# A change to a kernel

A Trainium2 kernel in raw Bass. Each change is traced through the code before it is run; then its result is given, and at the end why.

## The inputs

From the reference program:

~~~python
kernel_name = 'mk_adj_preln_d2_adj_r2_287347'
_drawn_inputs = setup_inputs
def setup_inputs(seed: int=0):
    np.random.seed(seed)
    _w = jnp.asarray
    def _rec_inputs():
        import jax
        import jax.numpy as jnp
        _gk = jax.random.key(seed)
        x = -0.0005207 + 1.001 * jax.random.normal(jax.random.fold_in(_gk, 1), (4096, 128), jnp.float32)
        _w = (1.0 + jnp.arange(4096, dtype=jnp.float32)) ** (-0.5)
        _w = _w / _w.mean()
        _pij = jnp.clip(0.000488281 * _w[:, None] * _w[None, :], 0.0, 1.0)
        _a = jax.random.uniform(jax.random.fold_in(_gk, 2), (4096, 4096)) < _pij
        _af = _a.astype(jnp.float32)
        adj = _af
        return (x, adj)
    x, adj = _rec_inputs()
    def _L0_gnn_setup():
        import jax, jax.numpy as jnp
        import numpy as np
        NEG_INF = -9000000000000000.0
        NEG_SLOPE = 0.2
        key = jax.random.key(seed)
        k1, k2, k3, k4 = jax.random.split(key, 4)
        N, d_in, d_out = (4096, 128, 128)
        x = jax.random.normal(k1, (N, d_in), dtype=jnp.float32)
        adj = jax.random.randint(k2, (N, N), 0, 2).astype(jnp.float32)
        W = jax.random.normal(k3, (d_in, d_out), dtype=jnp.float32) * (1.0 / np.sqrt(d_in))
        a = jax.random.normal(k4, (2 * d_out,), dtype=jnp.float32) * (1.0 / np.sqrt(2 * d_out))
        return {'x': x, 'adj': adj, 'W': W, 'a': a}
    _L0_gnn_all = _L0_gnn_setup()
    _L0_gnn_in = {k: v for k, v in _L0_gnn_all.items() if k in ('W', 'a')}
    del _L0_gnn_all
    def _L1_gnn_setup():
        import jax, jax.numpy as jnp
        import numpy as np
        N = 4096
        D = 128
        CUTOFF = 1.0
        MU = 1.0
        SIGMA = 0.5
        def sensitivity(r, mu, sigma):
            return jnp.exp(-(1.0 / r - 1.0 / mu) ** 2 / (2.0 * sigma * sigma))
        key = jax.random.key(seed)
        k_z, k_d, k_w = jax.random.split(key, 3)
        z = jax.random.normal(k_z, (N, D), dtype=jnp.float32)
        dist_matrix = jax.random.uniform(k_d, (N, N), dtype=jnp.float32) * 2.0 + 0.05
        W = jax.random.normal(k_w, (D, D), dtype=jnp.float32)
        B = jnp.zeros((D,), dtype=jnp.float32)
        return {'z': z, 'dist_matrix': dist_matrix, 'W': W, 'B': B}
    _L1_gnn_all = _L1_gnn_setup()
    _L1_gnn_in = {k: v for k, v in _L1_gnn_all.items() if k in ('W', 'B')}
    del _L1_gnn_all
    return {'x': x, 'adj': adj, 'L0_gnn_W': _L0_gnn_in['W'], 'L0_gnn_a': _L0_gnn_in['a'], 'L1_gnn_W': _L1_gnn_in['W'], 'L1_gnn_B': _L1_gnn_in['B']}
def setup_inputs(seed=0):
    import zlib
    import numpy as np
    out = dict(_drawn_inputs(seed))
    spreads = {'L1_gnn_B': (0.0, 0.1)}
    factors = {}
    for name, (base, spread) in spreads.items():
        noise = np.random.default_rng([zlib.crc32(name.encode()), seed]).standard_normal(out[name].shape)
        drawn = base * np.exp(spread * noise) if base else spread * noise
        out[name] = jnp.asarray(drawn.astype(out[name].dtype))
    for name, factor in factors.items():
        out[name] = (out[name] * factor).astype(out[name].dtype)
    return out
~~~

## The kernel

This version passes the check below. Parts that the changes do not touch are left out, as marked.

~~~python
import concourse.bass as bass
from concourse import mybir
from contextlib import ExitStack
REDUCE_MAX = bass.bass_isa.ReduceOp.max
N, D, P = 4096, 128, 128
NB = N // P
SG = 4
HR = N // SG
KB = HR // P
CC = 4
CW = N // CC
HK = 4
CHUNKS = SG * CC * 2
AR = 6
BW = 512
E1 = D + 1
QA, AA, ONE, WH, SS, DD, TW = 0, 1, 2, 3, 131, 132, 133
GW, AQ, GQ = E1 + 1, 0, 1
# ... lines 19 to 23 left out
G1_STEPS = 6
RECIPROCAL_MAX = 1.0e18
TINY = 1.0e-30
EPS = 1e-5
SLOPE = 0.2
RANGE = 20.0
MASKED = -3.0e38
BELOW_ONE = 1.0 - 2.0 ** -24
EDGE = 4096.0
TAKEN = -1.0
SKIPPED = 8192.0
GE = 8
RING_GROUPS = 4
LANES = 16
STEPS = SG * CC
# ... lines 39 to 44 stand in the diff
    for i in range(1, n):
        at = int((low + (high - low) * i / n) ** 2) // 8 * 8
        if all(abs(at - b) >= 16 for b in bounds):
            bounds.add(at)
    bounds = sorted(bounds)
    return [(lo // BW, lo % BW, lo % BW + hi - lo) for lo, hi in zip(bounds, bounds[1:])]
SEGMENTS = [segments(n) for n in (21, 14, 11, 10)]
def chunk(i):
    s = i // (2 * CC)
    first = 1 if s == 0 else s
    return s, (first + i % (2 * CC) // 2) % CC, i % 2
def is_diagonal(i):
    s, c, _ = chunk(i)
    return s == c
def column_step(s):
    return next(n for n in range(CC * s, CC * s + CC) if chunk(2 * n)[1] == 0)
PIECES = [((0, 1, 2, 3), 32, 16, 32, 4), ((4, 5, 6, 7), 24, 16, 16, 4), ((8, 9, 10, 11), 24, 8, 32, 4),
# ... lines 62 to 65 left out
LANE_SLOTS = [own for _, _, own, _, _ in PIECES]
LANE_GROUPS = [own // GE for own in LANE_SLOTS]
REST = [slots - own for _, slots, own, _, _ in PIECES]
SHARED_SLOTS = [shared for _, _, _, shared, _ in PIECES]
SHARED_ROUNDS = [(LEFT if n == HANDED else shared) // 8 for n, shared in enumerate(SHARED_SLOTS)]
SET_LANES = [lanes for _, _, _, _, lanes in PIECES]
SHARES = [n for n, shared in enumerate(SHARED_SLOTS) if shared]
# ... lines 73 to 75 left out
PIECE_OF_GROUP = [n for n, own in enumerate(LANE_GROUPS) for _ in range(own + (n in SHARES))]
SUPER_OF_GROUP = [SUPER_OF_PIECE[n] for n in PIECE_OF_GROUP]
IS_SHARED = [g == FIRST_GROUP[n] + LANE_GROUPS[n] for g, n in enumerate(PIECE_OF_GROUP)]
ROWS_OF_GROUP = [TURNS[n] if IS_SHARED[g] else GE for g, n in enumerate(PIECE_OF_GROUP)]
LAST_TURNS = ROWS_OF_GROUP[-1]
MAX_LANE = max(LANE_SLOTS)
MAX_SLOTS = max(slots for _, slots, _, _, _ in PIECES)
OL = 8
# ... lines 84 to 86 left out
def piece_segments(n):
    s = SUPER_OF_PIECE[n]
    columns = {chunk(2 * step)[1] for step in PIECES[n][0]}
    return [x for x in SEGMENTS[s] if x[0] // 2 in columns]
NCAND = max(len(piece_segments(n)) for n in range(len(PIECES))) * 8
DVE_CHECKED = [0, 1, 2, 4, 6, 10, 11, 14, 18, 20, 22, 26, 28]
ACT_CHECKED = [i for i in range(CHUNKS) if i not in DVE_CHECKED]
CLEARED = 6
CLEANED = [i for i in range(CHUNKS) if is_diagonal(i) and i != CLEARED]
# ... lines 96 to 118 left out
OWN_WEIGHTS_AT = {8: 0, 17: 1, 22: 2, CHUNKS: 3}
ADD_OWN_AT = {13: 0, 21: 1, 29: 2}
def gnn_program(nc, x, adj, w0, a0, w1, b1, out):
# ... lines 122 to 124 left out
    adj_chunks = adj.rearrange("(s h k p) (c n) -> s c h p k n", s=SG, h=2, k=HK, p=P, n=CW)
# ... lines 126 to 132 left out
    with ctx:
        def sb(name, shape, dt=fp32):
            return ctx.enter_context(nc.sbuf_tensor(name, shape, dt))
        def sem(name):
            return ctx.enter_context(nc.semaphore(name))
        ring = sb("adj_ring", [P, AR, HK * CW])
        x_sb = sb("x_sb", [P, NB, D])
# ... lines 140 to 152 left out
        summed = sb("summed", [P, KB, E1])
# ... lines 154 to 160 left out
        code_w = sb("code_w", [P, N // BW, P], bf16)
        codes = sb("codes", [P, BW], bf16)
# ... lines 163 to 190 left out
        index = sb("index", [P, 3, MAX_LANE], i32)
# ... lines 192 to 220 left out
        rden = sb("rden", [P, KB])
# ... lines 222 to 227 left out
        ring_hi = ring[:, :, :].bitcast(bf16).rearrange("p r (n two) -> p r n two", two=2)[:, :, :, 1]
# ... lines 229 to 231 left out
        hub_rows = hub_w[:, 0, :, :].rearrange("p b i -> p (b i)")[:, 0:E1]
# ... lines 233 to 236 left out
        g_adj, g_score, g_weight, g_wT = (ring[:, n, :] for n in range(4))
        row = ring[:, 4, :]
        g_diag_d = ring[:, 5, 0:GB * P]
# ... lines 240 to 260 left out
        s_by_oct = general_mem[:, NB * 32:NB * 32 + KB * KB * OL]
        def hn_block(b):
            return general_mem[:, b % 16 * D:(b % 16 + 1) * D]
        def diagonal_of(i):
            slot = ring[:, i % AR, :]
            return bass.AP(slot.tensor, slot.offset + i % 2 * HK * P, [list(slot.ap[0]), [CW + P, HK], [1, P]])
        bank = [ctx.enter_context(nc.psum_tensor(f"bank{n}", [P, 512], fp32)) for n in range(8)]
        def col_weights(s):
            return hub_w[:, :, :, :].rearrange("p a b i -> p (a b) i") if s == 2 else col_w[:, :, :]
        def word_bank(step, half):
            return bank[2 * (step % 2) + half]
        def acc_bank(s, n):
            return bank[n if s == SG - 1 else 4 + n]
        def acc_of(s, t):
            return acc_bank(s, t // 3)[:, t % 3 * E1:(t % 3 + 1) * E1]
        w_loaded, a_loaded, hub_whe_loaded = sem("w_loaded"), sem("a_loaded"), sem("hub_whe_loaded")
        aq_set, rows_scaled, rows_scaled_v = (sem(n) for n in ("aq_set", "rows_scaled", "rows_scaled_v"))
        x_loaded = [sem(f"x_loaded{o}") for o in range(XO)]
        adj_ready = [sem(f"adj_ready{c}") for c in range(AR)]
        small_set, ident_set, mask_step, masks_set, code_set, tail_set = (
            sem(n) for n in ("small_set", "ident_set", "mask_step", "masks_set", "code_set", "tail_set"))
        w0T_done, w0T_copied, wa_done, wa_copied = (
            sem(n) for n in ("w0T_done", "w0T_copied", "wa_done", "wa_copied"))
        stats_set, moments_set, std_set, rstd_set, shift_set, hn_done, hT_done, hT_copied = (
            sem(n) for n in ("stats_set", "moments_set", "std_set", "rstd_set", "shift_set", "hn_done", "hT_done", "hT_copied"))
        whe_done, whe_copied = sem("whe_done"), sem("whe_copied")
        ends_step, ends_reduced, dmax_set, end_max_set, a_set, qa_set, sd_set, pair_done, self_set = (
            sem(n) for n in ("ends_step", "ends_reduced", "dmax_set", "end_max_set", "a_set", "qa_set", "sd_set",
# ... lines 289 to 296 stand in the diff
        col_turned, hub_square_clear, col_w_set, col_added = (
            sem(n) for n in ("col_turned", "hub_square_clear", "col_w_set", "col_added"))
        picked, removed, full_seen, placed_set, words_done, decode_step, index_set, bits_set, table_stored = (
            sem(n) for n in ("picked", "removed", "full_seen", "placed_set", "words_done", "decode_step", "index_set", "bits_set",
                             "table_stored"))
        gathered = [sem(f"gathered{g}") for g in range(RING_GROUPS)]
        last_gathered = [sem(f"last_gathered{e}") for e in range(LAST_TURNS)]
        part_weighed = sem("part_weighed")
        weight_step, spread_set, scattered, acc_read, epilogue_step, stored = (
            sem(n) for n in ("weight_step", "spread_set", "scattered", "acc_read", "epilogue_step",
                             "stored"))
        part_spread, part_scattered, part_inverse, part_finished, own_w_set, own_added = (
            sem(n) for n in ("part_spread", "part_scattered", "part_inverse", "part_finished", "own_w_set", "own_added"))
        shared_set, s_by_quad_set, oct_set, s_by_oct_set, quads_done, r_quad_set, merged, shared_cand_set, shared_picked, shared_removed = (
            sem(n) for n in ("shared_set", "s_by_quad_set", "oct_set", "s_by_oct_set", "quads_done", "r_quad_set", "merged", "shared_cand_set",
                             "shared_picked", "shared_removed"))
        shared_placed_set, shared_seen, shared_done, shared_step, shared_index_set, shared_on_set = (
            sem(n) for n in ("shared_placed_set", "shared_seen", "shared_done", "shared_step", "shared_index_set",
                             "shared_on_set"))
        judged, bad_reduced, flag_set = (sem(n) for n in ("judged", "bad_reduced", "flag_set"))
        g_x, g_w1, g_b1, g_ones, g_loaded, g_diag, g_drow, g_drow_set = (
            sem(n) for n in ("g_x", "g_w1", "g_b1", "g_ones", "g_loaded", "g_diag", "g_drow", "g_drow_set"))
        g0_vec, g0_exp, g0_tr, g0_ev, g0_mm, g0_std, g0_h2tr, g0_h2T, g0_msg = (
            sem(n) for n in ("g0_vec", "g0_exp", "g0_tr", "g0_ev", "g0_mm", "g0_std", "g0_h2tr",
                             "g0_h2T", "g0_msg"))
        g1_loaded, g1_vec, g1_act, g1_tr, g1_ev, g1_mm, g1_row_free = (
            sem(n) for n in ("g1_loaded", "g1_vec", "g1_act", "g1_tr", "g1_ev", "g1_mm", "g1_row_free"))
        def gathered_upto(g):
            return 16 * sum(ROWS_OF_GROUP[m] for m in range(g % RING_GROUPS, g + 1, RING_GROUPS))
        block = ctx.enter_context(nc.Block())
        @block.sync
# ... lines 328 to 335 stand in the diff
            for o in range(XO):
                sp.dma_start(x_sb[:, o * BPO:(o + 1) * BPO, :], x_octants[o // 2, o % 2]).then_inc(x_loaded[o], 16)
            for i in range(AR):
                load_chunk(i)
            for i in range(AR, CHUNKS):
                old = i - AR
                sp.wait_ge(packed, old + 1)
                if chunk(old)[1] == 0:
                    sp.wait_ge(col_turned, 2 * chunk(old)[0] + chunk(old)[2] + 1)
                if chunk(old)[0] == 0 and chunk(old)[2] == 0:
                    sp.wait_ge(hub_turned, old + 2)
                if old in DVE_CHECKED:
                    sp.wait_ge(checked_v, DVE_CHECKED.index(old) + 1)
                else:
                    sp.wait_ge(checked_a, ACT_CHECKED.index(old) + 1)
# ... lines 351 to 353 left out
            for n, (lo, hi) in enumerate(LAST_PARTS):
                sp.wait_ge(part_finished, n + 1)
                sp.dma_start(out_supers[SG - 1][:, lo:hi, :],
                             x_sb[:, (SG - 1) * KB + lo:(SG - 1) * KB + hi, :]).then_inc(stored, 16)
            sp.wait_ge(flag_set, 1)
            general = sp.value_load(flag[0:1, 0:1])
            with sp.If(general != 0):
                sp.wait_ge(stored, 16 * STORES)
                for o in range(XO):
                    sp.dma_start(x_sb[:, o * BPO:(o + 1) * BPO, :], x_octants[o // 2, o % 2]).then_inc(g_x, 16)
                sp.dma_start(w1_sb, w1).then_inc(g_w1, 16)
                sp.dma_start(b1_sb, b1.partition_broadcast(P)).then_inc(g_b1, 16)
                def load_row_tile(sup, k):
                    if not (isinstance(sup, int) and sup + k == 0):
                        sp.wait_ge(g0_vec, G0_STEPS * (sup * KB + k - 1) + 1)
                    sp.dma_start(g_adj, adj_tiles[sup, k]).then_inc(g_loaded, 16)
                def store_and_load(sup, k, before):
                    sp.wait_ge(g1_vec, G1_STEPS * (sup * KB + k))
                    sp.dma_start(out_tiles[before], g_out).then_inc(g1_row_free, 16)
                    sp.dma_start(g_adj, adj_tiles[sup, k]).then_inc(g1_loaded, 16)
                for k in range(KB):
                    load_row_tile(0, k)
                with sp.Fori(1, SG) as sup:
                    for k in range(KB):
                        load_row_tile(sup, k)
                sp.nop().then_inc(g1_row_free, 16)
                sp.wait_ge(g0_vec, G0_STEPS * (NB - 1) + 1)
                sp.dma_start(g_adj, adj_tiles[0, 0]).then_inc(g1_loaded, 16)
                for k in range(1, KB):
                    store_and_load(0, k, (0, k - 1))
                with sp.Fori(1, SG) as sup:
# ... lines 385 to 387 left out
                sp.wait_ge(g1_vec, G1_STEPS * NB)
                sp.dma_start(out_tiles[SG - 1, KB - 1], g_out).then_inc(g1_row_free, 16)
                sp.wait_ge(g1_row_free, 16 * (NB + 1))
            sp.wait_ge(stored, 16 * STORES)
        @block.gpsimd
        def _(pool):
# ... lines 394 to 397 left out
            nc.gpsimd.tensor_scalar(offdiag[:, :], ident[:, :], -1.0, 1.0, ALU.mult, ALU.add).then_inc(code_set, 1)
# ... lines 399 to 414 left out
            for b in range(N // BW):
                nc.gpsimd.memset(code_w[64:128, b, :], float(BW * b // 64)).then_inc(code_set, 1)
            pool.wait_ge(code_set, KB + 6 + N // BW)
# ... lines 418 to 430 left out
            def scale_rows(s):
                blocks = slice(s * KB, (s + 1) * KB)
                nc.gpsimd.tensor_tensor(scaled[:, blocks, GQ:GQ + E1], whe[:, blocks, ONE:ONE + E1],
                                        whe[:, blocks, QA:QA + 1].broadcast_to([P, KB, E1]),
# ... lines 435 to 449 left out
            for g in range(GROUPS):
                n = PIECE_OF_GROUP[g]
                if IS_SHARED[g]:
                    pool.wait_ge(shared_index_set, SHARES.index(n) + 1)
# ... lines 454 to 457 left out
                for t in range(ROWS_OF_GROUP[g]):
                    at = (g - FIRST_GROUP[n]) * GE + t
                    row_of = shared_index[:, SHARES.index(n) % 2, t:t + 1] if IS_SHARED[g] else index[:, n % 3, at:at + 1]
# ... lines 461 to 468 left out
            pool.wait_ge(checked_v, NVC)
# ... lines 470 to 475 left out
            pool.wait_ge(checked_a, NAC)
            nc.gpsimd.tensor_scalar(excess[:, :], sizes[:, :], 2.0, None, ALU.mult).then_inc(judged, 1)
            pool.wait_ge(judged, 4)
            nc.gpsimd.tensor_tensor(excess[:, :], excess[:, :], signs[:, :], ALU.add).then_inc(judged, 1)
# ... lines 480 to 483 left out
        def _(pe):
# ... lines 485 to 508 left out
            def turn_hub(i):
                if i:
                    pe.wait_ge(hub_kept, i)
                if i == CLEARED:
                    pe.wait_ge(diag_cleared, 1)
                columns = ring_hi[:, i % AR, 0:CW].rearrange("p (m b) -> p b m", b=KB)
                for half in range(2):
                    for b in range(4):
                        last = nc.tensor.matmul(bank[4 + half][:, b * P:(b + 1) * P], columns[:, 4 * half + b, :],
                                                ident_bf[:, :], start=True, stop=True, skip_group_check=True)
                    last.then_inc(hub_turned, 1)
            def turn_columns(i):
                s, c, h = chunk(i)
                to = bank[6] if s == 0 else bank[7]
# ... lines 523 to 532 left out
                for k in range(HK):
                    if s + h + k:
                        last = nc.tensor.matmul(to[:, k * P:(k + 1) * P], ring_hi[:, i % AR, k * CW:k * CW + P],
                                                ident_bf[:, :], start=True, stop=True, skip_group_check=True)
                last.then_inc(col_turned, 1)
            def pack(i):
                s, c, h = chunk(i)
                step = i // 2
                pe.wait_ge(adj_ready[i % AR], (i // AR + 1) * 16)
                if i == 0:
                    pe.wait_ge(code_set, KB + 6 + N // BW)
                if i == CLEARED:
                    pe.wait_ge(diag_cleared, 1)
                if i in CLEANED:
                    pe.wait_ge(diag_clean, CLEANED.index(i) + 1)
# ... lines 548 to 553 stand in the diff
                        nc.tensor.matmul(to[:, :], code_w[:, 2 * c + half, :], codes[:, :], start=True, stop=False,
                                         skip_group_check=True)
                    for k in ks:
                        row_at = k % HK * CW + half * BW
                        own = k * P - half * BW
                        if i in CLEANED and 0 <= own < BW:
                            parts = [(0, own), (own + P, BW)]
                            nc.tensor.matmul(to[:, own:own + P], pack_w[:, k, :], clean[:, i % 2, k % HK, :],
                                             start=False, stop=(k == KB - 1), skip_group_check=True)
                        else:
                            parts = [(0, BW)]
                        for lo, hi in parts:
                            if hi > lo:
# ... lines 567 to 572 stand in the diff
                pe.wait_ge(s_by_bit_set, 1)
                nc.tensor.matmul(bank[6][:, 0:NB * KB], lane_j, s_by_bit, start=True,
                                 stop=True).then_inc(s_slots_done, 1)
            def row_scores(s, half):
                if s == 0:
                    to = bank[4 + half]
                elif s == 1:
                    pe.wait_ge(col_w_set, 2)
                    to = bank[5 + half]
                else:
                    if half:
                        pe.wait_ge(r_rows_set, 2 * s + 1)
                    elif s == 2:
                        pe.wait_ge(shared_on_set, 2)
                    else:
                        pe.wait_ge(col_w_set, 6)
                    to = bank[7]
                for b in range(4):
                    nb = KB * s + 4 * half + b
                    last = nc.tensor.transpose(to[:, b * P:(b + 1) * P], whe[:, nb, SS:SS + 1].broadcast_to([P, P]),
                                               ident[:, :])
                last.then_inc(r_rows_done, 1)
            def hub_group(m):
# ... lines 596 to 598 left out
                for b in range(4):
                    last = nc.tensor.matmul(bank[7][:, 0:E1], hub_w[:, m % 2, b, :],
                                            whe[:, 4 * HUB_ORDER[m] + b, ONE:ONE + E1],
                                            start=(m + b == 0), stop=(m + b == XO + 2))
                last.then_inc(hub_added, 1)
            def place(n):
                to = bank[4] if n == 0 else bank[7]
# ... lines 606 to 616 left out
                own, sets = (own_oct, LANES) if SET_LANES[n] == OL else (own_lane, 32)
                for q in range(SET_LANES[n]):
                    at = MERGE_COL + q * REST[n]
                    last = nc.tensor.matmul(to[0:sets, at:at + REST[n]], own[:, q, :],
# ... lines 621 to 623 left out
                if LANE_GROUPS[n]:
                    pe.wait_ge(placed_set, n + 1)
                    for g in range(LANE_GROUPS[n]):
                        last = nc.tensor.matmul(to[:, g * GE:(g + 1) * GE], placed[:, g, :], turn_of_p[:, :],
                                                start=True, stop=True, skip_group_check=True)
                    last.then_inc(words_done, 1)
            def place_shared(n):
                to = bank[4] if n == 0 else bank[7]
                if LANE_GROUPS[n]:
                    pe.wait_ge(bits_set, n + 1)
                pe.wait_ge(shared_placed_set, SHARES.index(n) + 1)
# ... lines 635 to 638 left out
                nc.tensor.matmul(to[:, SHARED_COL:SHARED_COL + TURNS[n]], words, turns, start=True, stop=True, skip_group_check=True).then_inc(shared_done, 1)
# ... lines 640 to 656 left out
            def add_columns(s):
# ... lines 658 to 664 left out
                elif s < SG - 1:
                    pe.wait_ge(acc_read, s)
                weights = col_weights(s)
                for t in range(KB):
                    if s == SG - 1 and t in (0, 6):
                        pe.wait_ge(scanned, 2 * (STEPS - 1) + t // 6)
                    last = nc.tensor.matmul(acc_of(s, t), weights[:, t, :], hub_whe[:, GQ:GQ + E1], start=(t % 3 == 0),
                                            stop=True, skip_group_check=True)
                last.then_inc(col_added, 1)
            def add_own(s):
                pe.wait_ge(own_w_set, s + 1)
                for t in range(KB):
                    last = nc.tensor.matmul(acc_of(s, t), own_w[:, t, :], whe[:, s * KB + t, ONE:ONE + E1], start=False,
                                            stop=True, skip_group_check=True)
                last.then_inc(own_added, 1)
            def scatter_turn(g, t):
# ... lines 681 to 683 left out
                return nc.tensor.matmul(acc_of(SUPER_OF_GROUP[g], t), spread[:, g % 2, at * KB:(at + 1) * KB, :],
                                        rows[:, g % RING_GROUPS * GE + turn, GQ:GQ + E1], start=False, stop=True,
# ... lines 686 to 703 left out
            def spread_hub():
                pe.wait_ge(hub_rows_set, 1)
                where = ident[:, :].rearrange("p (m t) -> p t m", t=KB)
                for t in range(KB):
                    last = nc.tensor.matmul(acc_of(0, t)[0:P // KB, :], where[:, t, :], hub_rows, start=False,
# ... lines 709 to 721 left out
            for i in range(CHUNKS):
# ... lines 723 to 807 left out
        def _(act):
# ... lines 809 to 812 left out
            def deviations(o):
                octant = slice(o * BPO, (o + 1) * BPO)
# ... lines 815 to 817 left out
            def normalise(o):
# ... lines 819 to 822 left out
                for b in range(o * BPO, (o + 1) * BPO):
                    last = nc.scalar.activation(hn_block(b), x_sb[:, b, :], ACT.Identity, bias=shift[:, b:b + 1],
# ... lines 825 to 828 left out
                nc.scalar.activation(hT[:, n * 512:(n + 1) * 512], bank[4 + n % 2][:, :],
                                     ACT.Relu).then_inc(hT_copied, 1)
            def copy_projection(n):
                for half in range(2):
                    act.wait_ge(whe_done, 2 * n + half + 1)
                    nb = 4 * n + 2 * half
                    nc.scalar.activation(whe[:, nb:nb + 2, WH:TW],
                                         bank[6 + half][:, 0:2 * (D + 2)].rearrange("p (b n) -> p b n", b=2),
                                         ACT.Copy).then_inc(whe_copied, 1)
            def keep_hub(i):
                c = chunk(i)[1]
                for half in range(2):
                    act.wait_ge(hub_turned, i + half + 1)
                    nc.scalar.activation(hub_mask[:, KB * c + 4 * half:KB * c + 4 * half + 4, :],
                                         bank[4 + half][:, :].rearrange("p (b i) -> p b i", b=4),
# ... lines 844 to 850 stand in the diff
                                     accum_out=signs[:, n:n + 1], saturate=False).then_inc(signed, 1)
                act.wait_ge(signed, n + 1)
                if i in ROW_WEIGHTS_AMID:
                    row_weights(*ROW_WEIGHTS_AMID[i])
                nc.scalar.activation(trash_a[:, :], ring[:, i % AR, :], ACT.Abs,
                                     accum_out=sizes[:, n:n + 1], saturate=False).then_inc(checked_a, 1)
            def row_weights(s, half):
                act.wait_ge(r_rows_done, 2 * s + half + 1)
                if s:
                    act.wait_ge(col_w_set, 2 * s)
                    act.wait_ge(r_hub_set, 1)
                source = bank[4 + half] if s == 0 else bank[5 + half] if s == 1 else bank[7]
                nc.scalar.activation(r_rows[:, 4 * half:4 * half + 4, :],
                                     source[:, :].rearrange("p (b i) -> p b i", b=4), ACT.Exp,
                                     scale=-(1 - SLOPE)).then_inc(r_rows_set, 1)
# ... lines 866 to 897 left out
            for i in range(CHUNKS):
# ... lines 899 to 904 left out
                if i == PAIR_SCORES_AT + 1:
                    act.wait_ge(quads_done, 2)
                    for h in range(2):
                        part = slice(h * P // 2, (h + 1) * P // 2)
# ... lines 909 to 911 left out
                if i == OCT_SCORES_AT + 2:
                    act.wait_ge(quads_done, 3)
                    for h in range(2):
                        part = slice(h * P // 2, (h + 1) * P // 2)
# ... lines 916 to 918 left out
                if i == HUB_ROWS_AT:
                    act.wait_ge(hub_added, XO)
                    nc.scalar.activation(hub_rows, bank[7][:, 0:E1], ACT.Copy).then_inc(hub_rows_set, 1)
                if i in OWN_WEIGHTS_AT:
                    own_weights(OWN_WEIGHTS_AT[i])
                if i == CHUNKS - 1:
# ... lines 925 to 958 left out
        def _(dve):
# ... lines 960 to 963 left out
            for n in range(7):
                w = 1 << n
                mask(nc.vector.tensor_scalar(iota[:, w:2 * w], iota[:, 0:w], float(w), None, ALU.add), 2 + n)
# ... lines 967 to 970 left out
            mask(nc.vector.tensor_tensor(part_of[:, :], part_mod[:, 0:1], quarter_of[:, :], ALU.add), 14)
            nc.vector.tensor_scalar(ident[:, :], iota[:, :], part_of[:, :], None, ALU.is_equal).then_inc(ident_set, 1)
            dve.wait_ge(ident_set, 1)
            nc.vector.tensor_reduce(lane_of_p[:, :], ident[:, :].rearrange("p (l j) -> p l j", j=KB), AX.X,
                                    ALU.add).then_inc(mask_step, 1)
            nc.vector.tensor_reduce(turn_of_p[:, :], ident[:, :].rearrange("p (l j) -> p j l", j=KB), AX.X,
                                    ALU.add).then_inc(mask_step, 1)
            nc.vector.tensor_reduce(bit_of_m[:, :], ident[:, :].rearrange("p (k l) -> p k l", k=KB), AX.X,
                                    ALU.add).then_inc(mask_step, 1)
            nc.vector.tensor_reduce(lane_of_m[:, :], ident[:, :].rearrange("p (k l) -> p l k", k=KB), AX.X,
                                    ALU.add).then_inc(mask_step, 1)
# ... lines 982 to 985 left out
            def moments(o):
                blocks = range(o * BPO, (o + 1) * BPO)
                dve.wait_ge(x_loaded[o], 16)
                for b in blocks:
                    last = nc.vector.bn_stats(stats[:, b, :], x_sb[:, b, :])
# ... lines 991 to 995 left out
            def deviation_inverse(o):
                octant = slice(o * BPO, (o + 1) * BPO)
# ... lines 998 to 1002 left out
            def check(i):
                n = DVE_CHECKED.index(i)
                dve.wait_ge(adj_ready[i % AR], (i // AR + 1) * 16)
                if n:
                    dve.wait_ge(checked_v, n)
                nc.vector.scalar_tensor_tensor(trash_v, ring[:, i % AR, :], 1.0, ring[:, i % AR, :],
                                               ALU.is_ge, ALU.not_equal,
                                               accum_out=bad_v[:, n:n + 1], saturate=False).then_inc(checked_v, 1)
            def scale_rows(s):
                blocks = slice(s * KB, (s + 1) * KB)
                dve.wait_ge(qa_set, 1)
                dve.wait_ge(whe_done, 2 * XO)
                nc.vector.tensor_tensor(scaled[:, blocks, GQ:GQ + E1], whe[:, blocks, ONE:ONE + E1],
                                        whe[:, blocks, QA:QA + 1].broadcast_to([P, KB, E1]),
                                        ALU.mult).then_inc(rows_scaled_v, 1)
            def clear_diagonal(i):
                dve.wait_ge(checked_v, DVE_CHECKED.index(i) + 1)
                dve.wait_ge(code_set, 1)
                own = diagonal_of(i)
                nc.vector.tensor_tensor(own, own, offdiag[:, :].rearrange("p (o n) -> p o n", o=1).broadcast_to([P, HK, P]),
                                        ALU.mult).then_inc(diag_cleared, 1)
            def clean_diagonal(i):
                dve.wait_ge(adj_ready[i % AR], (i // AR + 1) * 16)
                dve.wait_ge(code_set, 1)
                if i >= 8:
                    dve.wait_ge(packed, i - 7 if i % 2 == 0 else i - 7)
                nc.vector.tensor_tensor(clean[:, i % 2, :, :], diagonal_of(i),
                                        offdiag[:, :].rearrange("p (o n) -> p o n", o=1).broadcast_to([P, HK, P]),
                                        ALU.mult).then_inc(diag_clean, 1)
            def scan(step):
# ... lines 1033 to 1042 stand in the diff
                    last.then_inc(scanned, 1)
            def pick(n):
                last_step = PIECES[n][0][-1]
                w = len(piece_segments(n)) * 8
                dve.wait_ge(scanned, 2 * last_step + 2)
                if n:
                    dve.wait_ge(merged, n)
                    dve.wait_ge(placed_set, n)
                    dve.wait_ge(full_seen, n)
                else:
                    dve.wait_ge(tail_set, 3 * KB + 1)
                nc.vector.tensor_reduce(full[:, n, 0:1], cand[:, 0:w].rearrange("p (g e) -> p g e", e=8)[:, :, 7],
                                        AX.X, ALU.max)
                for r in range(ROUNDS[n]):
                    best = slots[:, 8 * r:8 * r + 8]
                    if r:
# ... lines 1059 to 1074 left out
            def pick_shared(n):
# ... lines 1076 to 1087 left out
                nc.vector.tensor_tensor(merge_to.rearrange("p (q r) -> p q r", q=lanes),
                                        source[0:sets, MERGE_COL:MERGE_COL + w].rearrange("p (q r) -> p q r", q=lanes),
                                        iota[0:sets, 0:lanes].rearrange("p (q o) -> p q o", o=1).broadcast_to(
                                            [sets, lanes, REST[n]]), ALU.add).then_inc(shared_cand_set, 1)
# ... lines 1092 to 1101 left out
                if n in SHARES:
                    if lanes == OL:
                        x, own = HK, quad_of_tq[0:sets, :]
                    elif TURNS[n] == KB:
                        x, own = HK, quad_of_tq[:, :]
                    else:
                        x, own = 2 * HK, pair_of_tq[:, :]
                    if n:
                        dve.wait_ge(shared_done, SHARES.index(n))
                    nc.vector.tensor_tensor(
                        shared_placed[0:sets, :].rearrange("p (x j) -> p x j", x=x),
                        best_of[:, 0:end].rearrange("p (o j) -> p o j", o=1).broadcast_to([sets, x, end]),
                        own.rearrange("p (x o) -> p x o", o=1).broadcast_to([sets, x, end]),
# ... lines 1115 to 1117 left out
            def decode_shared(n):
                o, w, lanes = SHARES.index(n), TURNS[n], SET_LANES[n]
# ... lines 1120 to 1157 left out
            def decode(n):
# ... lines 1159 to 1171 left out
                nc.vector.scalar_tensor_tensor(index[:, n % 3, 0:w], words_i[:, 0:w], 4095, empty_i[:, 0:w],
# ... lines 1173 to 1185 left out
            def edge_weights(g):
                n, s = PIECE_OF_GROUP[g], SUPER_OF_GROUP[g]
                at, w = g % RING_GROUPS * GE, ROWS_OF_GROUP[g]
                mine = slice((g - FIRST_GROUP[n]) * GE, (g - FIRST_GROUP[n] + 1) * GE)
# ... lines 1190 to 1192 left out
                if IS_SHARED[g]:
                    o = SHARES.index(n)
# ... lines 1195 to 1276 left out
            def column(i):
# ... lines 1278 to 1280 left out
                    dve.wait_ge(r_rows_set, 2 * s + 2)
                    if s == 0:
                        dve.wait_ge(hub_whe_loaded, 16)
                    elif s == 2:
                        dve.wait_ge(hub_spread, 1)
                    else:
                        dve.wait_ge(col_added, (s + 1) // 2)
                dve.wait_ge(col_turned, 2 * s + h + 1)
                first = 1 if s + h == 0 else 0
                at = slice(h * HK * LANES, (h + 1) * HK * LANES)
                half = weights[:, :, at].rearrange("p t (k l) -> p t k l", k=HK)
                r_half = r_rows[:, :, at].rearrange("p t (k l) -> p t k l", k=HK)
                if first:
                    nc.vector.memset(half[:, :, 0:first, :], 0.0).then_inc(hub_square_clear, 1)
                source = bank[6] if s == 0 else bank[7]
# ... lines 1296 to 1302 stand in the diff
                for n, (lo, hi) in enumerate(LAST_PARTS):
                    sums = acc_bank(s, n)[:, 0:(hi - lo) * E1].rearrange("p (t e) -> p t e", e=E1)
# ... lines 1305 to 1317 stand in the diff
                dve.wait_ge(own_added, SG)
                dve.wait_ge(acc_read, SG - 1)
                sums = acc_bank(SG - 1, n)[:, 0:(hi - lo) * E1].rearrange("p (t e) -> p t e", e=E1)
                nc.vector.reciprocal(rden[:, lo:hi], sums[:, :, 0]).then_inc(part_inverse, 1)
                dve.wait_ge(part_inverse, n + 1)
                for t in range(lo, hi):
                    own = x_sb[:, (SG - 1) * KB + t, :]
                    last = nc.vector.scalar_tensor_tensor(own, acc_of(SG - 1, t)[:, 1:E1], rden[:, t:t + 1], own, ALU.mult,
                                                          ALU.add)
                last.then_inc(part_finished, 1)
            def set_flag():
                dve.wait_ge(bad_reduced, 1)
                nc.vector.tensor_reduce(flag[0:1, :], bank[7][0:1, 0:NBAD], AX.X, ALU.max).then_inc(flag_set, 1)
            moments(0)
            dve.wait_ge(w0T_done, 1)
# ... lines 1333 to 1343 left out
            nc.vector.tensor_reduce(kq_of_m[:, :, :], ident[:, :].rearrange("p (k q c) -> p k c q", k=KB, q=HK), AX.X,
                                    ALU.add).then_inc(shared_set, 1)
            nc.vector.tensor_reduce(quad_of_m[:, :], lane_of_m[:, :].rearrange("p (q c) -> p q c", q=HK), AX.X,
                                    ALU.add).then_inc(mask_step, 1)
            nc.vector.tensor_reduce(quad_of_e[:, :], ident[:, :].rearrange("p (q j) -> p q j", q=HK), AX.X,
                                    ALU.add).then_inc(shared_set, 1)
            nc.vector.tensor_reduce(hq_of_e[:, :], ident[:, :].rearrange("p (x j) -> p x j", x=2 * HK), AX.X,
                                    ALU.add).then_inc(mask_step, 1)
            nc.vector.tensor_reduce(quad_of_tq[:, :], ident[0:32, 0:32].rearrange("p (t q) -> p q t", q=HK), AX.X,
                                    ALU.add).then_inc(mask_step, 1)
            nc.vector.tensor_reduce(turn_of_tq[:, :], ident[0:32, 0:32].rearrange("p (t q) -> p t q", q=HK), AX.X,
                                    ALU.add).then_inc(shared_set, 1)
            nc.vector.tensor_reduce(pair_of_tq[:, :], ident[0:32, 0:32].rearrange("p (u x) -> p x u", u=HK), AX.X,
                                    ALU.add).then_inc(mask_step, 1)
            nc.vector.tensor_reduce(half_of_tq[:, :], ident[0:32, 0:32].rearrange("p (u x) -> p u x", u=HK), AX.X,
                                    ALU.add).then_inc(shared_set, 1)
# ... lines 1360 to 1365 left out
            nc.vector.tensor_reduce(kc_of_m, ident[:, :].rearrange("p (k q c) -> p k c q", k=KB, q=2), AX.X,
                                    ALU.add).then_inc(oct_set, 1)
            nc.vector.tensor_reduce(oct_of_m[:, :], lane_of_m[:, :].rearrange("p (q c) -> p q c", q=2), AX.X,
                                    ALU.add).then_inc(oct_set, 1)
# ... lines 1370 to 1383 left out
            for n, (col, op, neg) in enumerate(((DD, ALU.max, False), (DD, ALU.min, True),
                                                (SS, ALU.max, False), (SS, ALU.min, True))):
                nc.vector.tensor_reduce(ends[:, n:n + 1], whe[:, :, col], AX.X, op, negate=neg).then_inc(ends_step, 1)
            nc.vector.tensor_tensor(sd_sum[:, :], whe[:, :, SS], whe[:, :, DD], ALU.add).then_inc(sd_set, 1)
# ... lines 1388 to 1405 left out
            for i in range(2, CHUNKS):
# ... lines 1407 to 1431 left out
                    column(i - 1)
                if i in SCAN_AT:
                    scan(SCAN_AT[i])
                if i in PICK_AT:
                    pick(PICK_AT[i])
                if i in CLEANED and i >= 2 * CC + 2:
                    clean_diagonal(i)
                if i in CHECK_LATE:
                    check(CHECK_LATE[i])
                for m in HUB_AT.get(i, ()):
                    hub(m)
                if i in WEIGH_AT:
                    weigh(WEIGH_AT[i])
                if i in EPILOGUE_AT:
                    epilogue(EPILOGUE_AT[i])
# ... lines 1447 to 1455 stand in the diff
            weigh_last(2)
            finish_last(0)
            weigh_last(3)
            finish_last(1)
            finish_last(2)
            set_flag()
            dve.wait_ge(flag_set, 1)
            general = dve.value_load(flag[0:1, 0:1])
            with dve.If(general != 0):
                nc.vector.memset(ones, 1.0).then_inc(g_ones, 1)
                for n in range(8):
                    if n >= 1:
                        dve.wait_ge(g_drow, n)
                    nc.vector.tensor_tensor(g_diag_d.rearrange("p (k i) -> p k i", k=GB),
                                            ident[:, :].rearrange("p (o i) -> p o i", o=1).broadcast_to([P, GB, P]),
# ... lines 1471 to 1475 left out
                with dve.Fori(0, NB) as t:
# ... lines 1477 to 1483 left out
                    own = g_score[:, bass.ds(t * P, P)]
                    step(nc.vector.tensor_tensor(own, own, offdiag[:, :], ALU.mult), 2)
                    step(nc.vector.tensor_tensor(g_score, g_score, row, ALU.add), 3)
                    step(nc.vector.tensor_scalar(s_tile[:, :], whe[:, bass.ds(t, 1), SS], 1.0, None, ALU.mult), 4)
                    step(nc.vector.tensor_reduce(top[:, :], g_score, AX.X, ALU.max), 5)
                    step(nc.vector.tensor_scalar(g_score, g_score, s_tile[:, :], None, ALU.add), 6)
                    step(nc.vector.scalar_tensor_tensor(g_score, g_score, SLOPE, g_score, ALU.mult, ALU.max), 7)
                    step(nc.vector.tensor_tensor(top_s[:, :], top[:, :], s_tile[:, :], ALU.add), 8)
# ... lines 1492 to 1495 left out
                    step(nc.vector.reciprocal(rden[:, 0:1], den[:, :]), 11)
                    dve.wait_ge(g0_mm, t + 1)
                    step(nc.vector.scalar_tensor_tensor(x1_tile, bank[4][:, 0:D], rden[:, 0:1],
                                                        x_sb[:, bass.ds(t, 1), :], ALU.mult, ALU.add), 12)
                    step(nc.vector.bn_stats(stats[:, 0, :], x1_tile), 13)
                    nc.vector.tensor_scalar(x_sb[:, bass.ds(t, 1), :], x1_tile, 1.0, None, ALU.mult).then_inc(g0_vec, 1)
# ... lines 1502 to 1507 left out
                    step(nc.vector.tensor_tensor(msg[:, bass.ds(t, 1), :], bank[6][:, 0:D], b1_sb, ALU.add), 18)
                with dve.Fori(0, NB) as t:
# ... lines 1510 to 1514 left out
                    step(nc.vector.tensor_tensor(g_weight, g_adj, g_wT, ALU.add), 2)
# ... lines 1516 to 1520 left out
                    for c in range(SG):
                        columns = slice(c * HR, (c + 1) * HR)
                        last = nc.vector.scalar_tensor_tensor(
                            g_weight[:, columns].rearrange("p (k q) -> p k q", k=KB),
                            g_adj[:, columns].rearrange("p (q k) -> p k q", k=KB), 1.0,
                            g_score[:, columns].rearrange("p (k q) -> p k q", k=KB), ALU.is_lt, ALU.mult)
# ... lines 1527 to 1529 left out
                    step(nc.vector.tensor_tensor(g_out, bank[4][:, 0:D], x_sb[:, bass.ds(t, 1), :],
                                                 ALU.add), 6)
# ... lines 1532 to 1545 left out
~~~

## The check

Each version is built for the chip and then run in the instruction-level simulator with its race detector on. The run must end, and the outputs must be finite and agree with the reference within bounds. A version can fail by a data race, a semaphore race, a deadlock, NaN or inf, wrong values, a read of memory that it has not written, or a refusal by the build. The simulator fills memory that was never written with NaN and refuses most reads of bytes that still belong to an earlier tile. The race detector takes semaphore waits and drains, with what follows from them, as order. Queue order serves between TensorE's matmuls and transposes, except in the row-tile case below; on another engine it does not order a compute instruction's write after an earlier compute instruction's read, whatever the distance. It also counts as data races, when nothing orders them, two engines on one PSUM bank and 32-partition quadrant, reads included; two matmuls from different row tiles of one tiling mode into one bank and quadrant; and two Pool instructions in which different Q7 cores both read or both write the same 16 partitions, the cores being counted from each operand's start partition. A wait on an engine's compute instruction covers its earlier compute instructions. Most reads of SBUF or PSUM bytes last written under another tensor's name are refused, padding included.

## Change 1, to the kernel above

~~~diff
--- before.py
+++ after.py
@@ -39,6 +39,7 @@
 LAST_PARTS = [(0, 3), (3, 6), (6, KB)]
 STORES = SG - 1 + len(LAST_PARTS)
 JUDGED = 6
+HALVED = [31]
 def segments(n):
     bounds = {P} | {BW * b for b in range(1, N // BW + 1)}
     low, high = P ** 0.5, N ** 0.5
@@ -289,8 +290,8 @@
                              "pair_done", "self_set"))
         s_by_bit_set, s_slots_done, r_slots_set, r_rows_done, r_rows_set = (
             sem(n) for n in ("s_by_bit_set", "s_slots_done", "r_slots_set", "r_rows_done", "r_rows_set"))
-        checked_v, signed, checked_a, diag_cleared, diag_clean, packed, scanned = (
-            sem(n) for n in ("checked_v", "signed", "checked_a", "diag_cleared", "diag_clean", "packed", "scanned"))
+        checked_v, signed, checked_a, diag_cleared, diag_clean, packed, half_packed, scanned = (
+            sem(n) for n in ("checked_v", "signed", "checked_a", "diag_cleared", "diag_clean", "packed", "half_packed", "scanned"))
         hub_turned, hub_kept, r_hub_set, hub_scaled, hub_w_set, hub_added, hub_rows_set, hub_spread = (
             sem(n) for n in ("hub_turned", "hub_kept", "r_hub_set", "hub_scaled", "hub_w_set", "hub_added", "hub_rows_set",
                              "hub_spread"))
@@ -328,8 +329,13 @@
         def _(sp):
             def load_chunk(i):
                 s, c, h = chunk(i)
-                sp.dma_start(ring[:, i % AR, :].rearrange("p (k n) -> p k n", k=HK),
-                             adj_chunks[s, c, h]).then_inc(adj_ready[i % AR], 16)
+                to = ring[:, i % AR, :].rearrange("p (k n) -> p k n", k=HK)
+                if i == CHUNKS - 1:
+                    for half in range(2):
+                        columns = slice(half * BW, (half + 1) * BW)
+                        sp.dma_start(to[:, :, columns], adj_chunks[s, c, h][:, :, columns]).then_inc(adj_ready[i % AR], 16)
+                else:
+                    sp.dma_start(to, adj_chunks[s, c, h]).then_inc(adj_ready[i % AR], 16)
             def store(s):
                 sp.wait_ge(acc_read, s + 1)
                 sp.dma_start(out_supers[s], x_sb[:, s * KB:(s + 1) * KB, :]).then_inc(stored, 16)
@@ -548,6 +554,8 @@
                 ks = [k for k in range(h * HK, (h + 1) * HK) if s or k]
                 for half in range(2):
                     to = word_bank(step, half)
+                    if i == CHUNKS - 1 and half:
+                        pe.wait_ge(adj_ready[i % AR], (i // AR + 2) * 16)
                     if h == 0:
                         if step >= 2:
                             pe.wait_ge(scanned, 2 * (step - 2) + half + 1)
@@ -567,6 +575,8 @@
                                 last = nc.tensor.matmul(to[:, lo:hi], pack_w[:, k, :],
                                                         ring_hi[:, i % AR, row_at + lo:row_at + hi], start=False,
                                                         stop=(k == KB - 1), skip_group_check=True)
+                    if i in HALVED and half == 0:
+                        last.then_inc(half_packed, 1)
                 last.then_inc(packed, 1)
             def lane_scores():
                 pe.wait_ge(masks_set, 1)
@@ -844,7 +854,7 @@
                                          ACT.Copy, saturate=False).then_inc(hub_kept, 1)
             def check(i):
                 n = ACT_CHECKED.index(i)
-                act.wait_ge(adj_ready[i % AR], (i // AR + 1) * 16)
+                act.wait_ge(adj_ready[i % AR], (i // AR + 1 + (i == CHUNKS - 1)) * 16)
                 if n >= 1:
                     act.wait_ge(checked_a, n)
                 nc.scalar.activation(trash_a[:, :], ring[:, i % AR, :], ACT.Sign, bias=below_one[:, :], scale=-1.0,
@@ -1033,10 +1043,13 @@
                 s, c, _ = chunk(2 * step)
                 n = next(m for m, piece in enumerate(PIECES) if step in piece[0])
                 mine = piece_segments(n)
-                dve.wait_ge(packed, 2 * step + 2)
                 if step == PIECES[n][0][0] and n:
                     dve.wait_ge(picked, sum(ROUNDS[:n]))
                 for half in range(2):
+                    if half == 0 and 2 * step + 1 in HALVED:
+                        dve.wait_ge(half_packed, HALVED.index(2 * step + 1) + 1)
+                    else:
+                        dve.wait_ge(packed, 2 * step + 2)
                     for at, (b, lo, hi) in enumerate(mine):
                         if b == 2 * c + half:
                             last = nc.vector.max(cand[:, at * 8:(at + 1) * 8], word_bank(step, half)[:, lo:hi])
@@ -1296,7 +1309,7 @@
                 turned = source[:, :].rearrange("p (k l t) -> p t k l", k=HK, t=KB)
                 nc.vector.scalar_tensor_tensor(half[:, :, first:HK, :], r_half[:, :, first:HK, :], hub_whe[:, AQ:AQ + 1],
                                                turned[:, :, first:HK, :], ALU.max, ALU.mult).then_inc(col_w_set, 1)
-            def epilogue(s):
+            def epilogue_inverse(s):
                 dve.wait_ge(scattered, max(g for g in range(GROUPS) if SUPER_OF_GROUP[g] == s) + 1)
                 if s == 0:
                     dve.wait_ge(hub_spread, 1)
@@ -1305,13 +1318,19 @@
                     if s:
                         dve.wait_ge(acc_read, s)
                     nc.vector.reciprocal(rden[:, lo:hi], sums[:, :, 0]).then_inc(epilogue_step, 1)
-                for n, (lo, hi) in enumerate(LAST_PARTS):
-                    dve.wait_ge(epilogue_step, 3 * s + n + 1)
-                    for t in range(lo, hi):
-                        own = x_sb[:, s * KB + t, :]
-                        last = nc.vector.scalar_tensor_tensor(own, acc_of(s, t)[:, 1:E1], rden[:, t:t + 1], own, ALU.mult,
-                                                              ALU.add)
-                last.then_inc(acc_read, 1)
+            def epilogue_part(s, n):
+                lo, hi = LAST_PARTS[n]
+                dve.wait_ge(epilogue_step, 3 * s + n + 1)
+                for t in range(lo, hi):
+                    own = x_sb[:, s * KB + t, :]
+                    last = nc.vector.scalar_tensor_tensor(own, acc_of(s, t)[:, 1:E1], rden[:, t:t + 1], own, ALU.mult,
+                                                          ALU.add)
+                return last
+            def epilogue(s):
+                epilogue_inverse(s)
+                epilogue_part(s, 0)
+                epilogue_part(s, 1)
+                epilogue_part(s, 2).then_inc(acc_read, 1)
             def finish_last(n):
                 lo, hi = LAST_PARTS[n]
                 dve.wait_ge(part_scattered, (hi + 1) // 2)
@@ -1447,9 +1466,12 @@
             weigh(7)
             scan(STEPS - 1)
             pick(4)
-            epilogue(2)
+            epilogue_inverse(2)
+            epilogue_part(2, 2)
             pick_shared(4)
+            epilogue_part(2, 0)
             decode_shared(4)
+            epilogue_part(2, 1).then_inc(acc_read, 1)
             weigh(8)
             weigh_last(0)
             weigh_last(1)
~~~

### Trace

1. The hunks, in the diff's order.
 - Constant `HALVED = [31]`.
 - New semaphore `half_packed`.
 - `load_chunk(31)` becomes two DMAs into ring slot 31 % 6 = 1, columns 0:512 and 512:1024 of each k. Each adds 16 to `adj_ready[1]`.
 - `pack(31)`, half 1: added wait on `adj_ready[1]`.
 - `pack(31)`, end of half 0: increment of `half_packed`.
 - ACT `check(31)`: larger `adj_ready` count.
 - `scan`: wait moved inside the half loop, with half 0 of step 15 on `half_packed`. Banks 2 and 3, `cand`.
 - `epilogue` split into inverse and parts; `rden`, `x_sb`, accumulator banks, `epilogue_step`, `acc_read`.
 - End of the DVE program: parts of epilogue 2 interleaved with `pick_shared(4)` and `decode_shared(4)`.

2. Counts on `adj_ready[1]`. Chunks 1, 7, 13, 19 and 25 use slot 1, each adding 16, so the value is 80 before chunk 31. The first DMA of chunk 31 takes it to 96 and the second to 112, if each is counted whole. `pack(31)` waits at `(i // AR + 1) * 16` = 6 * 16 = 96. Half 1 waits at 7 * 16 = 112. ACT waits at (5 + 1 + 1) * 16 = 112. The totals agree, and nothing hangs on them.

3. Are the earlier 80 settled before the two new DMAs start? SP's loop for i = 31 has old = 25 and waits `packed` 26 and, since 25 is not in DVE_CHECKED, `checked_a`. Both readers of chunk 25 waited 80, so chunk 25 had fully landed. Only the two new DMAs can move the semaphore from 80 onward, and the old readers of slot 1 have ended. `turn_columns(25)` reads the slot only if chunk(25)[1] is 0: s = 3, c = (3 + 0) % 4 = 3, so it does not.

4. Can the wait at 96 be met by anything but the first DMA? The code is
 `for half in range(2): ... sp.dma_start(to[:, :, columns], ...).then_inc(adj_ready[i % AR], 16)`
 with no wait between the two issues, so both are in flight. Each has 128 partitions outermost on both sides, so k = 16 and each of 16 SDMA engines posts its own +1. The Trainium skill, under DMA: Bandwidth & Descriptors, states that completion is not FIFO per issuing engine. It also states that two in-flight DMAs sharing one semaphore let the later one's early completions fill the count, so a wait for the first can pass before it has landed. Here 80 + 10 from the first + 6 from the second = 96. Taken as whole increments, the second DMA finishing first also gives 96. Nothing in the code orders the two.

5. What follows that wait? PE's `pack(31)`, half 0, issues matmuls on `ring_hi[:, 1, row_at + lo:row_at + hi]` with row_at = k % 4 * 1024 and lo:hi = 0:512, for k = 4..7. Those bytes lie in the first DMA's destination. Is there another wait before half 0 that covers the first DMA? `diag_cleared` is for i = 6 only. For CLEANED, chunk(31) is s = 3, c = (3 + 3) % 4 = 2, not diagonal. The `if h == 0` branch is not taken, as h = 1. Nothing printed there closes it. The 112 wait comes inside `if i == CHUNKS - 1 and half:`, after half 0's matmuls. So the wait at 96 is one that either of two unordered increments can meet, with a possible read of bytes still being written behind it.

6. Do the surrounding semaphores offer an excuse? Several printed streams share one semaphore, but their visible waits need the full total: `gathered_upto(g)` sums every row of the group, and `stored` is awaited at 16 * STORES. Where single transfers are awaited, the code has separate names, `last_gathered{e}` and `x_loaded{o}`. The new 96 wait is a partial count over two open DMAs.

7. Does `half_packed` mark the right instruction? In `pack(31)`, half 0, `parts = [(0, BW)]`, and `last` is the k = 7 matmul of bank 2, since `word_bank(15, 0)` = bank[2 * 1 + 0]. Its increment covers earlier PE work, including the h = 0 matmuls of step 15. DVE's half 0 scan waits for 1 and reads bank 2, while PE writes bank 3. The banks are distinct, so no conflict. Half 1 waits `packed` at 32. For the other steps 2 * step + 1 is not 31, and both halves wait `packed` at 2 * step + 2 as before.

8. Does the earlier scan upset `add_columns(3)`? At t = 0 it waits `scanned` 30, meaning steps 0 to 14, and bank 0 was last read in step 14. At t = 6 it waits 31, the half 0 scan of step 15, and then writes bank 2, which that scan has just read. Bank 3 is not an accumulator of super 3. That holds.

9. Are the split DMAs legal? Destination and source both keep the shape [128, 4, 512] fp32 with partitions in dim 0 and 2 KiB runs. The two column ranges are disjoint and cover the slot, and the ACT check reads the whole slot after 112, the full total. Legal.

10. Epilogue order. `epilogue_inverse(2)` writes `rden` for all three parts and increments `epilogue_step` to 7, 8 and 9. `epilogue_part(2, 2)` waits 9, which covers the earlier ones. Parts 0 and 1 wait 7 and 8, already met. `x_sb` blocks are disjoint per t. `acc_read` rises to 3 on part 1, now the last issued, and a wait on it covers the earlier DVE parts, so `store(2)` at 3 is safe. `finish_last` rewrites `rden` after `dve.wait_ge(acc_read, SG - 1)` = 3, so the moved reads are finished.

11. Could delaying `acc_read` = 3 block PE before `place_shared(4)` completes? `add_columns` waits `acc_read` only for s < 3, at most 2, in the printed branch. The order of PE's main loop is left out, so no claim of a hang rests on it. `pick_shared(4)` and `decode_shared(4)` work on bank 7, while super 2's accumulators are banks 4 to 6, so the deferred parts still find their sums unless an unseen line writes there.

12. Weighing. The rest of the change closes on printed lines, but for what step 11 leaves open. The standing fault is the 96 wait of `pack(31)`, satisfiable by either half's completion. It exists in the program whichever half lands first, so a detector of ambiguous waits should see it on every schedule. The related data race on ring slot 1 is a consequence, and wrong values depend on timing. A semaphore race is the forecast. The remaining doubt is that the detector may treat increments from one SP queue as ordered.

Verdict before the run: it fails with a semaphore race (chance of passing: 17 in 100).

### Result

The version failed with a semaphore race.

~~~text
SemaphoreRace: PE (I-1646) waits for semaphore $115 adj_ready1 >= 96, which can be met by SP (I-153) (incremented it to 96) and also by SP (I-154) (incremented it to 112): on hardware the wait may pass after either.
~~~

## Trying a fix

Steps 4 and 5 found this fault. SP (I-153) and SP (I-154) are the two DMAs of chunk 31, and PE (I-1646) is the wait of `pack(31)` at 96 on `adj_ready1`. The repair tried here counts the second DMA on a semaphore that is idle by then.

~~~diff
--- before.py
+++ after.py
@@ -332,7 +332,7 @@
                 to = ring[:, i % AR, :].rearrange("p (k n) -> p k n", k=HK)
                 if i == CHUNKS - 1:
-                    for half in range(2):
+                    for half, ready in enumerate((adj_ready[i % AR], x_loaded[0])):
                         columns = slice(half * BW, (half + 1) * BW)
-                        sp.dma_start(to[:, :, columns], adj_chunks[s, c, h][:, :, columns]).then_inc(adj_ready[i % AR], 16)
+                        sp.dma_start(to[:, :, columns], adj_chunks[s, c, h][:, :, columns]).then_inc(ready, 16)
                 else:
                     sp.dma_start(to, adj_chunks[s, c, h]).then_inc(adj_ready[i % AR], 16)
@@ -556,5 +556,5 @@
                     to = word_bank(step, half)
                     if i == CHUNKS - 1 and half:
-                        pe.wait_ge(adj_ready[i % AR], (i // AR + 2) * 16)
+                        pe.wait_ge(x_loaded[0], 32)
                     if h == 0:
                         if step >= 2:
@@ -855,5 +855,7 @@
             def check(i):
                 n = ACT_CHECKED.index(i)
-                act.wait_ge(adj_ready[i % AR], (i // AR + 1 + (i == CHUNKS - 1)) * 16)
+                act.wait_ge(adj_ready[i % AR], (i // AR + 1) * 16)
+                if i == CHUNKS - 1:
+                    act.wait_ge(x_loaded[0], 32)
                 if n >= 1:
                     act.wait_ge(checked_a, n)
~~~

Only the first half can now bring `adj_ready[1]` from 80 to 96, and only the second brings `x_loaded[0]` from 16 to 32. The reuse needs the first 16 settled: DVE waits for them in `moments(0)` before any `checked_v` that SP awaits, so the new increment is ordered after them. ACT waits for both halves. No semaphore is added. The risk left is a hidden fault in the reordered epilogue or an unseen use of `x_loaded[0]`. Chance of passing: 88 in 100.

The patched version passed the check.

The run confirms that with the second DMA counted on `x_loaded[0]` no fault is reported, and the race did not hide a second one; nothing was run on a chip. The patch cures the fault: both DMAs stay in flight together and half 0 still waits for the first alone. It gives up one meaning per semaphore, since `x_loaded[0]` now serves `x_sb` and the ring. A second semaphore is not the only possible repair: a wait at 112 before half 0 would also cover the first DMA, but half 0 would then wait for both. The epilogue hunk was not tested alone.

## Why change 1 failed

The rule for DMAs on one semaphore is that an increment which a wait does not count must be ordered after that wait, or after the increments that the wait counts. The increment of SP (I-154) is ordered after neither, and the message says that the wait at 96 may pass after either DMA. Issue order on one queue gives no such order, and the Trainium skill's page on DMA bandwidth and descriptors says that two DMAs in flight on one semaphore can fill each other's count. Before the change, chunk 31 was one DMA, so the same count took all of it. On a chip, half 0 could read columns 0:512 partly stale (not run).

The trace in hindsight. The forecast was right, and by the reported cause. Steps 4 and 5 decided it, with the closed history from step 3. Step 3 is wrong in one detail: it counts two readers of chunk 25, but `chunk(25)` is s = 3, c = 3, so 25 is in CLEANED and `clean_diagonal(25)` on DVE also reads slot 1. Its conclusion stands, because that reader waits for 80 too and `pack(25)` waits `diag_clean` before `packed` reaches 26. Step 11 rested on PE's left-out main loop and on unseen lines that might write banks 4 to 6, and said so. The result settles the doubt in step 12 whether increments from one SP queue count as ordered: for these two DMAs they do not. The patched version keeps `half_packed`, the moved scan wait and the split epilogue unchanged, so the closings of steps 7, 8 and 10 agree with a simulator pass.

To carry over. When one DMA is split into two that are in flight together, check whether any consumer waits for only the first part on a semaphore both increment; that partial count does not identify which DMA landed.
